# A change to a kernel

A Trainium2 kernel in raw Bass. Each change is traced through the code before it is run; then its result is given, and at the end why.

## The inputs

The reference program's inputs, by name, type and shape:

~~~text
x: float32 [64, 32, 256]
cond_2048: float32 [64, 256]
L0_cond_W_ih: float32 [256, 768]
L0_cond_W_hh: float32 [256, 768]
L0_cond_b_ih: float32 [768]
L0_cond_b_hh: float32 [768]
L0_attn_Wq: float32 [2048, 256]
L0_attn_Wk: float32 [2048, 256]
L0_attn_Wv: float32 [2048, 256]
L0_attn_Wo: float32 [256, 2048]
L0_attn_gq: float32 [128]
L0_attn_gk: float32 [128]
L0_cond2_b: float32 [256]
L0_ffn_w_gate: float32 [1024, 256]
L0_ffn_w_up: float32 [1024, 256]
L0_ffn_w_down: float32 [256, 1024]
L0_ffn_ln_weight: float32 [1024]
L1_cond_W_emb: float32 [256, 512]
L1_cond_b_emb: float32 [512]
L1_cond_g_norm: float32 [256]
L1_cond_W_qkv: float32 [256, 768]
L1_cond_g_q: float32 [16]
L1_cond_g_k: float32 [16]
L1_cond_W_out: float32 [256, 256]
L1_attn_gamma: float32 [256]
L1_attn_Wq: float32 [256, 2048]
L1_attn_Wkv: float32 [256, 256]
L1_attn_Wo: float32 [2048, 256]
L1_ffn_w_fc: float32 [1024, 256]
L1_ffn_w_proj: float32 [256, 1024]
~~~

## The kernel

This version passes the check below. Parts that the changes do not touch are left out, as marked.

~~~python
from contextlib import ExitStack
import numpy as np
import concourse.bass as bass
from concourse import mybir
F32 = mybir.dt.float32
BF16 = mybir.dt.bfloat16
I32 = mybir.dt.int32
ALU = mybir.AluOpType
ACT = mybir.ActivationFunctionType
AX = mybir.AxisListType
P = 128
B, T, D = 64, 32, 256
KD = D // P
H, HD = 16, 128
# ... lines 15 to 17 left out
GB = P // T
NA = 8
BA = B // NA
TA = BA * T
GA = TA // P
HU = H // 2
UNITS = 2 * NA
HT = 4
QK_TILES = HU
V_TILES = H * HD // 512
TILES = QK_TILES
PAIRS = GA * HU // HT
HP = HU // PAIRS
# ... lines 31 to 33 left out
SHRINKS = np.linspace(0.4, 1.0, 16)
NS = len(SHRINKS)
PIECES = 8
# ... lines 37 to 48 left out
        self.sem, self.per_trip, self.n = sem, per_trip, 0
    def raised_by(self, ins):
        self.n += 1
        ins.then_inc(self.sem, 1)
        return ins
    def at(self, trip, n):
        return trip * self.per_trip + n
    def end_trip(self):
        assert self.n == self.per_trip, (self.sem, self.n, self.per_trip)
        self.n = 0
def layers(nc, io, out):
    with ExitStack() as ctx:
# ... lines 61 to 66 left out
        ident = sb("ident", [P, P])
# ... lines 68 to 75 left out
        cols = sb("cols", [P, 18])
        kmask = sb("kmask", [P, 10])
        w_big = sb("w_big", [P, 4, KD * H * HD])
        gru_mem = sb("gru_mem", [P, 2 * H * TA])
        work = sb("work", [P, 13312])
# ... lines 81 to 86 stand in the diff
        up_q = ffn_mem[:, F:2 * F].bitcast(BF16).rearrange("p (k n) -> p k n", k=KD)
        down_q = ffn_mem[:, 2 * F:3 * F].bitcast(BF16).rearrange("p (k n) -> p k n", k=KF)
# ... lines 89 to 95 left out
        stats = sb("stats", [P, 448])
        psum = ctx.enter_context(nc.psum_tensor("psum", [P, 8, 512], F32))
        def bank(b):
            return psum[:, b, :]
        def bank_bf(b):
            return psum[:, b, :].bitcast(BF16)
# ... lines 102 to 105 left out
        GK0, B0, BE0, GN0, GM0, WM0 = 0, 2, 4, 8, 10, 12
# ... lines 107 to 147 left out
        p_rows = work[:, 9728:10240]
        att_t = work[:, 10240:10752].rearrange("p (e i) -> p e i", i=T)
        o_t = gru_mem[:, 0:H * TA].rearrange("p (h n) -> p h n", h=H)
        qk_ms = stats[:, 0:32]
        qk_r = stats[:, 32:64]
        row_max = stats[:, 64:80]
        row_sum = stats[:, 80:96]
        x_t = work[:, 10752:11264].rearrange("p (k n) -> p k n", k=KD)
        y_t = work[:, 11264:11776].rearrange("p (k n) -> p k n", k=KD)
        y_tok = work[:, 11776:12288].rearrange("p (g n) -> p g n", g=GA)
        yq = work[:, 12288:12544].bitcast(BF16)
        yq_t = work[:, 12544:12800].bitcast(BF16).rearrange("p (k n) -> p k n", k=KD)
        sil = work[:, 12800:13312]
        hid = gru_mem[:, 4096:5120]
# ... lines 162 to 165 left out
        y_max, y_scale, gate_a, up_a = (stats[:, 320 + 4 * j:320 + 4 * j + GA] for j in range(4))
        h_ss, h_ms, h_r, h_max, h_rc, h_f, *h_as = (stats[:, 336 + j:337 + j] for j in range(6 + GA))
        w_all = w_big[:, :, :].rearrange("p w n -> p (w n)")
        wq1 = w_all[:, 0:4096].rearrange("p (k n) -> p k n", k=KD)
        wo1 = w_all[:, 4096:8192].rearrange("p (h n) -> p h n", h=H)
        w_qkv = w_all[:, 8192:9728].rearrange("p (k n) -> p k n", k=KD)
        w_out = w_all[:, 9728:10240].rearrange("p (k n) -> p k n", k=KD)
        w_kv = w_all[:, 10752:11520].rearrange("p (k n) -> p k n", k=KD)
# ... lines 174 to 182 stand in the diff
        k_blocks = work[:, 3072:5120].rearrange("p (k b h j) -> p k b h j", k=KD, b=GB, h=HU)
        c_v = work[:, 5120:6144].rearrange("p (g h d) -> p g h d", g=GA, h=H)
        c_q_t = work[:, 6144:6656].rearrange("p (g k n) -> p g k n", g=GA, k=KD)
        c_p = work[:, 6656:7168]
        c_o = work[:, 7168:7424].rearrange("p (k n) -> p k n", k=KD)
        c_att = work[:, 7680:8704].rearrange("p (g e j) -> p g e j", g=GA, j=T)
        x_ms, x_rms = stats[:, 0:GA], stats[:, 4:4 + GA]
        rms_eps = sb("rms_eps", [P, GA])
        head_eps = sb("head_eps", [P, 1])
        picks = sb("picks", [P, 32 + PAIRS - 1])
        NC = GA * 2 * H
        c_ms, c_r, c_tmp = (stats[:, 8 + NC * j:8 + NC * (j + 1)] for j in range(3))
# ... lines 195 to 214 left out
        const_in, gru_in, steps_in, emb_in, raw_in, w5_in, wqk_in, wv_in, wo_in, x_in, x2_out, v_in = \
# ... lines 216 to 220 left out
        raw_sum_on, raw_sum_all, prep_step = tally("raw_sum_on", 0), tally("raw_sum_all", 0), tally("prep_step", 0)
# ... lines 222 to 247 left out
        hid_step = tally("hid_step", 10)
        wb_in, w_out_in, xc_in, xr_in, y_out = (sem(n) for n in ("wb_in", "w_out_in", "xc_in", "xr_in", "y_out"))
        pads_on, w_out_on = tally("pads_on", 0), tally("w_out_on", 0)
# ... lines 251 to 264 left out
        x3_turned, xt2_on, conv2_on, fc_sum, relu_on, h2_on, res_on, pj_sum, y_on = \
            (tally(n, k) for n, k in (
                ("x3_turned", 1), ("xt2_on", 1), ("conv2_on", 2 * T), ("fc_sum", KF), ("relu_on", KF), ("h2_on", KF),
# ... lines 268 to 273 stand in the diff
            if isinstance(c, int) and c == NA - 1:
                return x_c, *(work[:, j * 512:(j + 1) * 512].rearrange("p (k n) -> p k n", k=KD) for j in range(2))
            return x3_buf, x3_t, y3_t
        def wo_out(c, g):
            return bank(g)[:, 0:D] if isinstance(c, int) and c == NA - 1 else bank(3)[:, g * D:(g + 1) * D]
# ... lines 279 to 289 left out
        def _(sp):
# ... lines 291 to 316 left out
            def load_values(unit, chunk, u):
                sp.dma_start(v_tok, v_by_group[:, bass.ds(chunk * GA, GA), u * HU * HD:(u + 1) * HU * HD])\
                    .then_inc(v_in, 16)
# ... lines 320 to 329 left out
            sp.dma_start(w_emb[:], io["W_emb"]).then_inc(emb_in, 16)
# ... lines 331 to 335 left out
            for dst, src in zip(raw, ("w_gate", "w_up", "w_down")):
                sp.dma_start(dst, io[src]).then_inc(raw_in, 16)
            sp.dma_start(x_in_buf, io["x_tok"][:, 0:GA, :]).then_inc(x_in, 16)
# ... lines 339 to 345 stand in the diff
                    sp.wait_ge(x1_on.sem, GA * i)
# ... lines 347 to 361 stand in the diff
            sp.wait_ge(w5_out, 16 * len(W5_PARTS))
            sp.dma_start(w5_back, w5_dram).then_inc(w5_again, 16)
            sp.wait_ge(x2_on.sem, GA * NA)
            sp.dma_start(out[:, GA * (NA - 1):GA * NA, :], x2).then_inc(y_out, 16)
            sp.wait_ge(y_out, 16)
            sp.dma_start(x_r, out[:, 0:GA, :]).then_inc(xr_in, 16)
            def load_c(c):
                sp.wait_ge(xn_on.sem, c)
                sp.dma_start(x_c, out[:, bass.ds(c * GA, GA), :]).then_inc(xc_in, 16)
# ... lines 371 to 389 left out
        def _(pe):
# ... lines 391 to 481 left out
            def turn_squares(unit):
                pe.wait_ge(ss_kept.sem, unit + 1)
                for g in range(GA):
                    mm = pe.transpose(bank(2)[:, TA + g * P:TA + (g + 1) * P], head_ss[:, g * P:(g + 1) * P], ident[:])
                mm.then_inc(ss_turned.sem, 1)
# ... lines 487 to 498 left out
            def outputs(unit):
                pe.wait_ge(p_on.sem, unit + 1)
                pe.wait_ge(v_in, 16 * unit + 16)
                for n in range(PAIRS):
                    g, half = n // 2, n % 2
                    if n >= 2:
                        pe.wait_ge(ot_on.sem, unit * PAIRS + n - 1)
# ... lines 506 to 509 left out
                    mm.then_inc(pv_sum.sem, 1)
# ... lines 511 to 521 stand in the diff
                pe.wait_ge(sil_on.sem, 2 * GA * c + 2 * GA)
# ... lines 523 to 527 left out
            def down(c, g):
                pe.wait_ge(hid_on.sem, 2 * GA * c + 2 * GA)
                pe.wait_ge(hqt_on.sem, GA * c + g + 1)
                if g:
                    pe.wait_ge(x2_on.sem, GA * c + g)
# ... lines 533 to 535 left out
            def turn_x1(c):
# ... lines 537 to 557 stand in the diff
                for g in groups:
                    for h in range(H):
# ... lines 560 to 566 stand in the diff
                qk_tiles(i, 1, (0,))
                turn_squares(2 * i)
# ... lines 569 to 581 left out
                if ffn:
                    pe.wait_ge(ot_on.sem, PAIRS * 2 * i)
# ... lines 584 to 606 left out
                if first:
                    pe.wait_ge(raw_sum_on.sem, 3)
                    pe.wait_ge(v_kept.sem, V_TILES * T // 2)
                    raw_sum_all.raised_by(pe.matmul(bank(7)[:, 0:3], ones[:], abs_sums, start=True, stop=True))
# ... lines 611 to 650 stand in the diff
            for n in range(QK_TILES):
                qk_tiles(0, 0, (n,))
# ... lines 653 to 655 left out
            square_sums(0, 3)
# ... lines 657 to 668 stand in the diff
                        pe.wait_ge(w5_kept.sem, n - 1)
# ... lines 670 to 708 left out
            def cond_project(c, g):
                pe.wait_ge(co_on.sem, GA * c + g + 1)
                for k in range(KD):
                    mm = pe.matmul(bank(c_bank(c) + 1)[:, g * D:(g + 1) * D], c_o[:, k, :], w_out[:, k, :],
                                   start=(k == 0), stop=(k == KD - 1))
                mm.then_inc(cw_sum.sem, 1)
# ... lines 715 to 783 left out
            def chunk1(i, cond, rot, ffn, prep, late):
# ... lines 785 to 860 left out
                if ffn and not cond:
                    pe.wait_ge(y_on.sem, ni)
# ... lines 863 to 872 stand in the diff
            pe.wait_ge(cqkv_kept.sem, 3)
            cond_turn(0, 0)
            cond_scores(0, 0)
# ... lines 876 to 897 stand in the diff
            turn_w5(range(4, 8))
            pe.wait_ge(x2_on.sem, NA * GA)
# ... lines 900 to 907 left out
        def _(act):
            for dst, src in ((w_hh, "W_hh"), (taps, "condT")):
                act.dma_start(dst, io[src]).then_inc(gru_in, 16)
# ... lines 911 to 1009 left out
            def keep_sums(unit):
                act.wait_ge(pick_sum.sem, unit * PAIRS + PAIRS)
                act.activation(head_ss, bank(2)[:, 0:TA], ACT.Identity, bias=head_eps[:]).then_inc(ss_kept.sem, 1)
            def keep_means(unit):
                act.wait_ge(ss_turned.sem, unit + 1)
                if not (isinstance(unit, int) and unit == 0):
                    act.wait_ge(r_on.sem, unit)
                act.activation(qk_ms.rearrange("p (n h o) -> p n o h", n=2 * GA, o=HP),
                               bank(2)[:, TA:2 * TA].rearrange("p (n o x) -> p n o x", n=2 * GA, o=HP)[:, :, :, 0:PAIRS],
                               ACT.Copy).then_inc(ms_on.sem, 1)
# ... lines 1020 to 1029 left out
            def spread_probs(unit):
# ... lines 1031 to 1033 left out
                else:
                    act.wait_ge(pv_sum.sem, unit * PAIRS)
# ... lines 1036 to 1039 left out
            def exps(unit):
                act.wait_ge(z_on.sem, unit + 1)
                act.activation(att, att, ACT.Exp).then_inc(e_on.sem, 1)
            def keep_outputs(unit, u, tiles):
                for n in tiles:
                    g, half = n // 2, n % 2
                    act.wait_ge(pv_sum.sem, unit * PAIRS + n + 1)
                    h0 = u * HU + half * HT
                    act.activation(o_t[:, h0:h0 + HT, g * P:(g + 1) * P],
# ... lines 1049 to 1058 stand in the diff
                    act.wait_ge(hms_on.sem, GA * c + g)
                act.activation(junk, hid, ACT.Square, accum_out=h_ss).then_inc(hss_on.sem, 1)
            def keep_hidden(c, g):
                act.wait_ge(hq_turned.sem, GA * c + g + 1)
                if g:
                    act.wait_ge(down_sum.sem, GA * c + g)
# ... lines 1065 to 1087 stand in the diff
                keep_qk(2 * i + 1, (0,))
                keep_means(2 * i)
# ... lines 1090 to 1122 left out
                else:
                    act.wait_ge(wo_sum.sem, GA * i)
                keep_outputs(2 * i, 0, range(PAIRS))
# ... lines 1126 to 1165 stand in the diff
                    src = bank(2 + n % 2).rearrange("p (j n) -> p j n", j=4)
                    if n < 4:
                        dst = fc_t[:, :, 2 * n * P:(2 * n + 2) * P].rearrange("p k (o n) -> p o k n", o=2)
                        src = src.rearrange("p (o k) n -> p o k n", o=2)
                    else:
                        o, f0 = (n - 4) // 2, 4 * (n % 2)
                        dst = proj_t[:, f0:f0 + 4, o * P:(o + 1) * P]
                    w5_kept.raised_by(act.activation(dst, src, ACT.Copy))
            def row_squares(c):
                act.wait_ge(xc_in, 16 * c + 16)
                for g in range(GA):
                    if not (isinstance(c, int) and c == 0 and g == 0):
                        act.wait_ge(xs_on.sem, GA * c + g)
                    act.activation(square_junk, rows_of(c)[:, g, :], ACT.Square, scale=float(D ** -0.5),
                                   accum_out=x_ms[:, g:g + 1]).then_inc(xs_on.sem, 1)
            def scale_rows(c):
                act.wait_ge(xr_on.sem, c + 1)
                if not (isinstance(c, int) and c == 0):
                    act.wait_ge(xn_turned.sem, c)
                for g in range(GA):
                    ins = act.activation(xn[:, g, :], rows_of(c)[:, g, :], ACT.Copy, scale=x_rms[:, g:g + 1])
                ins.then_inc(xn_on.sem, 1)
# ... lines 1188 to 1222 left out
            def cond_exps(c, g):
                act.wait_ge(cz_on.sem, GA * c + g + 1)
                act.activation(c_att[:, g], c_att[:, g], ACT.Exp).then_inc(ce_on.sem, 1)
            def keep_cond_outputs(c, g):
                act.wait_ge(cpv_sum.sem, GA * c + g + 1)
                if not (isinstance(c, int) and c == 0 and g == 0):
                    act.wait_ge(cw_sum.sem, GA * c + g)
                act.activation(c_o.rearrange("p k n -> p (k n)"), bank(c_bank(c))[:, 0:KD * P], ACT.Copy).then_inc(co_on.sem, 1)
# ... lines 1231 to 1305 left out
            keep_qk(0, range(QK_TILES))
            keep_values(T // 2 - 1, 0)
# ... lines 1308 to 1345 stand in the diff
            keep_w5(range(4, 8))
# ... lines 1347 to 1354 left out
        def _(pool):
# ... lines 1356 to 1408 left out
            def head_rms(unit):
                pool.wait_ge(ms_on.sem, unit + 1)
                if not (isinstance(unit, int) and unit == 0):
                    pool.wait_ge(z_on.sem, unit)
                pool.tensor_tensor(qk_r, qk_ms, minus_half[:, 0:2 * GA * HU], ALU.pow).then_inc(r_on.sem, 1)
# ... lines 1414 to 1429 stand in the diff
                pool.wait_ge(xms_on.sem, c + 1)
                pool.tensor_tensor(x_rms, x_ms, minus_half[:, 0:GA], ALU.pow).then_inc(xr_on.sem, 1)
# ... lines 1432 to 1444 left out
            def chunk1(i, cond, rot, ffn, prep, late):
# ... lines 1446 to 1451 left out
                if ffn:
                    relu_squares(i - 1)
# ... lines 1454 to 1466 stand in the diff
            hidden_rms(NA - 1, 1)
# ... lines 1468 to 1476 left out
        def _(dve):
            def link(ins, step=prep_step, trip=0, fill=None):
                step.raised_by(ins)
                if fill is not None:
                    next(fill, None)
                dve.wait_ge(step.sem, step.at(trip, step.n))
# ... lines 1483 to 1498 left out
            def rsqrt(link_up, y, x, tmp):
                link_up(dve.tensor_scalar(tmp.bitcast(I32), x.bitcast(I32), 1, None, ALU.logical_shift_right))
                link_up(dve.tensor_scalar(y.bitcast(I32), tmp.bitcast(I32), -1.0, float(0x5f3759df), ALU.mult, ALU.add))
                for _ in range(3):
                    link_up(dve.tensor_tensor(tmp, y, y, ALU.mult))
                    link_up(dve.scalar_tensor_tensor(tmp, tmp, -0.5, x, ALU.mult, ALU.mult))
                    link_up(dve.scalar_tensor_tensor(y, tmp, 1.5, y, ALU.add, ALU.mult))
# ... lines 1506 to 1602 left out
            def films():
                dve.wait_ge(film_sum.sem, 1)
                for m in range(4):
                    src = bank(6)[:, m * B:(m + 1) * B]
# ... lines 1607 to 1615 left out
            def ternary():
# ... lines 1617 to 1619 left out
                for j, dst in enumerate((gate_q, up_q, down_q)):
# ... lines 1621 to 1631 stand in the diff
                ulink(dve.tensor_tensor(by_group_t, by_group_t, k_r, ALU.mult))
# ... lines 1633 to 1638 left out
            def soft_out(unit):
# ... lines 1640 to 1649 left out
            def quantise_y(c, flink):
                dve.wait_ge(ytok_on.sem, c + 1)
# ... lines 1652 to 1662 left out
            def hidden(c, g, halves):
                for half in halves:
                    n = 2 * g + half
                    dve.wait_ge(gu_sum.sem, 4 * GA * c + 2 * n + 2)
                    dve.wait_ge(sil_on.sem, 2 * GA * c + n + 1)
# ... lines 1668 to 1675 stand in the diff
                    dve.wait_ge(hq_on.sem, GA * c + g)
                dve.tensor_tensor(hid_w, hid, ln_row, ALU.mult).then_inc(hidw_on.sem, 1)
            def quantise_hidden(c, g, flink):
                dve.wait_ge(hss_on.sem, GA * c + g + 1)
                dve.tensor_scalar(h_ms, h_ss, 1.0 / F, 1e-6, ALU.mult, ALU.add).then_inc(hms_on.sem, 1)
# ... lines 1681 to 1691 left out
            def add_ffn(c, g):
# ... lines 1693 to 1704 stand in the diff
                    link(ins, ffn_step, c)
                def tail_link(ins):
                    link(ins, hid_step, c - 1)
# ... lines 1708 to 1725 left out
                if ffn:
                    dve.wait_ge(x_in, 16 * c + 16)
                    if tail:
                        dve.wait_ge(x2_on.sem, GA * c)
# ... lines 1730 to 1733 left out
                soft_out(2 * i + 1)
# ... lines 1735 to 1757 stand in the diff
                return tab.unsqueeze(1).broadcast_to([P, n, T])
            def film_rows(c, clink):
# ... lines 1760 to 1762 left out
                for j, op in ((0, ALU.mult), (1, ALU.add)):
                    for k in range(KD):
                        src = bank(4)[:, k * TA:(k + 1) * TA] if j == 0 else xn_t[:, k, :]
# ... lines 1766 to 1845 left out
            def chunk1(i, cond, rot, ffn, prep, late):
# ... lines 1847 to 1899 left out
                if ffn and not cond:
                    dve.wait_ge(y_out, 16 * ni + 16)
                    dve.wait_ge(pj_sum.sem, ni + 1)
                    dve.tensor_tensor(y_buf.rearrange("p g n -> p (g n)"), bank(6),
                                      ffn1(ni)[0].rearrange("p g n -> p (g n)"), ALU.add).then_inc(y_on.sem, 1)
# ... lines 1905 to 1908 left out
                if rot:
                    r_step.end_trip()
# ... lines 1911 to 1922 stand in the diff
                link(ins, ffn_step, NA - 1)
            def hlink(ins):
                link(ins, hid_step, NA - 1)
# ... lines 1926 to 1955 stand in the diff
            ffn_step.end_trip()
# ... lines 1957 to 1970 left out
    scale = np.float32(HD ** -0.5)
# ... lines 1972 to 2025 left out
    io = {n[3:]: nc.dram_tensor(n, v.shape, F32, kind="ExternalInput").ap() for n, v in arrays.items()}
# ... lines 2027 to 2030 left out
~~~

## The check

Each version is built for the chip and then run in the instruction-level simulator with its race detector on. The run must end, and the outputs must be finite and agree with the reference within bounds. A version can fail by a data race, a semaphore race, a deadlock, NaN or inf, wrong values, a read of memory that it has not written, or a refusal by the build. The simulator fills memory that was never written with NaN and refuses most reads of bytes that still belong to an earlier tile. The race detector takes semaphore waits and drains, with what follows from them, as order. Queue order serves between TensorE's matmuls and transposes, except in the row-tile case below; on another engine it does not order a compute instruction's write after an earlier compute instruction's read, whatever the distance. It also counts as data races, when nothing orders them, two engines on one PSUM bank and 32-partition quadrant, reads included; two matmuls from different row tiles of one tiling mode into one bank and quadrant; and two Pool instructions in which different Q7 cores both read or both write the same 16 partitions, the cores being counted from each operand's start partition. A wait on an engine's compute instruction covers its earlier compute instructions. Most reads of SBUF or PSUM bytes last written under another tensor's name are refused, padding included.

## Change 1, to the kernel above

~~~diff
--- before.py
+++ after.py
@@ -81,6 +81,7 @@
         probs_t = sb("probs_t", [P, H, P])
         x_res = sb("x_res", [P, 2 * GA, D])
         x_in_buf, x1 = x_res[:, 0:GA, :], x_res[:, GA:2 * GA, :]
+        x1_late = w_big[:, 2, 3328:3840].rearrange("p (g n) -> p g n", g=GA)
         x2 = w_big[:, 2, 2048:2560].rearrange("p (g n) -> p g n", g=GA)
         ffn_mem = sb("ffn_mem", [P, 4 * F])
         gate_q = ffn_mem[:, 0:F].bitcast(BF16).rearrange("p (k n) -> p k n", k=KD)
@@ -174,9 +175,9 @@
         o1_t = w_all[:, 11520:15616].rearrange("p (h n) -> p h n", h=H)
         y_buf = w_all[:, 15616:16128].rearrange("p (g n) -> p g n", g=GA)
         square_junk = w_emb[:, 0:D]
-        first_rows = work[:, 9216:9728].rearrange("p (g n) -> p g n", g=GA)
         x_c, x_r = x_in_buf, x1
         xn = work[:, 0:512].rearrange("p (g n) -> p g n", g=GA)
+        first_rows = xn
         xn_t = work[:, 512:1024].rearrange("p (k n) -> p k n", k=KD)
         c_qk = work[:, 1024:2048].rearrange("p (g n) -> p g n", g=GA)
         c_sq = work[:, 2048:3072].rearrange("p (g n) -> p g n", g=GA)
@@ -268,6 +269,20 @@
                 ("res_on", 1), ("pj_sum", 1), ("y_on", 1)))
         c_step, r_step = tally("c_step", 24), tally("r_step", 9)
         block = ctx.enter_context(nc.Block())
+        def x1_of(c):
+            return x1_late if isinstance(c, int) and c == NA - 2 else x1
+        def x1_bank(c):
+            return bank(3) if isinstance(c, int) and c >= NA - 2 else bank(7)
+        def y_bank(c):
+            return bank(2) if isinstance(c, int) and c == NA - 1 else bank(6)
+        def yq_bank(c):
+            return bank_bf(3) if isinstance(c, int) and c == NA - 1 else bank_bf(7)
+        def gu_bank(c, n):
+            return 2 if isinstance(c, int) and c == NA - 1 and n % 2 else 6
+        def sil_of(c, n):
+            return p_rows if isinstance(c, int) and c == NA - 1 and n % 2 else sil
+        def gu_free(c, n):
+            return 2 * GA * c + (n - 1 if isinstance(c, int) and c == NA - 1 else n)
         def rows_of(c):
             return first_rows if isinstance(c, int) and c == 0 else x_c
         def ffn1(c):
@@ -339,7 +354,7 @@
             def store_x2(c):
                 sp.wait_ge(x2_on.sem, GA * c + GA)
                 sp.dma_start(out[:, bass.ds(GA * c, GA), :], x2).then_inc(x2_out, 16)
-            def chunk(i, tail, ffn, more):
+            def chunk(i, tail, ffn):
                 if tail:
                     store_x2(i - 2)
                 if ffn:
@@ -347,15 +362,28 @@
                     sp.dma_start(x_in_buf, io["x_tok"][:, bass.ds(GA * i, GA), :]).then_inc(x_in, 16)
                 sp.wait_ge(pv_sum.sem, 2 * PAIRS * i + PAIRS)
                 load_values(2 * i + 1, i, 1)
-                if more:
-                    sp.wait_ge(pv_sum.sem, 2 * PAIRS * i + 2 * PAIRS)
-                    load_values(2 * i + 2, i + 1, 0)
-            chunk(0, False, False, True)
-            chunk(1, False, True, True)
+                sp.wait_ge(pv_sum.sem, 2 * PAIRS * i + 2 * PAIRS)
+                load_values(2 * i + 2, i + 1, 0)
+            def last_chunk(i):
+                for dst, src in ((w_qkv, "W_qkv"), (w_kv, "W_kv")):
+                    sp.dma_start(dst, io[src]).then_inc(wb_in, 16)
+                sp.dma_start(w_out, io["W_out"]).then_inc(w_out_in, 16)
+                sp.wait_ge(x2_out, 16)
+                sp.dma_start(first_rows, out[:, 0:GA, :]).then_inc(xc_in, 16)
+                sp.wait_ge(x1_on.sem, GA * i)
+                sp.dma_start(x_in_buf, io["x_tok"][:, GA * i:GA * i + GA, :]).then_inc(x_in, 16)
+                store_x2(i - 2)
+                sp.wait_ge(pv_sum.sem, 2 * PAIRS * i + PAIRS)
+                load_values(2 * i + 1, i, 1)
+                sp.wait_ge(proj_sum.sem, UNITS * TILES)
+                for dst, src in ((wq1, "Wq1"), (wo1, "Wo1")):
+                    sp.dma_start(dst, io[src]).then_inc(wb_in, 16)
+                store_x2(i - 1)
+            chunk(0, False, False)
+            chunk(1, False, True)
             with sp.Fori(0, NA - 3) as last:
-                chunk(last + 2, True, True, True)
-            chunk(NA - 1, True, True, False)
-            store_x2(NA - 2)
+                chunk(last + 2, True, True)
+            last_chunk(NA - 1)
             sp.wait_ge(x1_on.sem, NA * GA)
             sp.wait_ge(xn_on.sem, 1)
             sp.dma_start(x_c, out[:, GA:2 * GA, :]).then_inc(xc_in, 16)
@@ -511,11 +539,11 @@
             def gate_up(c, n):
                 g, half = n // 2, n % 2
                 for j, w in ((0, gate_q), (1, up_q)):
-                    if n:
-                        pe.wait_ge((sil_on, hid_on)[j].sem, 2 * GA * c + n)
+                    if gu_free(c, n) > 2 * GA * c if isinstance(c, int) else n:
+                        pe.wait_ge((sil_on, hid_on)[j].sem, gu_free(c, n))
                     for k in range(KD):
-                        mm = pe.matmul(bank(6 + j), yq_t[:, k, g * P:(g + 1) * P], w[:, k, half * 512:(half + 1) * 512],
-                                       start=(k == 0), stop=(k == KD - 1))
+                        mm = pe.matmul(bank(gu_bank(c, n) + j), yq_t[:, k, g * P:(g + 1) * P],
+                                       w[:, k, half * 512:(half + 1) * 512], start=(k == 0), stop=(k == KD - 1))
                     mm.then_inc(gu_sum.sem, 1)
             def down_turn(c, g):
                 pe.wait_ge(hq_on.sem, GA * c + g + 1)
@@ -537,21 +565,21 @@
                 pe.wait_ge(x1_on.sem, GA * c + GA)
                 for k in range(KD):
                     for g in range(GA):
-                        mm = pe.transpose(bank(7)[:, k * TA + g * P:k * TA + (g + 1) * P],
-                                          x1[:, g, k * P:(k + 1) * P], ident[:])
+                        mm = pe.transpose(x1_bank(c)[:, k * TA + g * P:k * TA + (g + 1) * P],
+                                          x1_of(c)[:, g, k * P:(k + 1) * P], ident[:])
                 mm.then_inc(x1_turned.sem, 1)
             def turn_y(c):
                 pe.wait_ge(conv_on.sem, 2 * T * c + 2 * T)
                 for g in range(GA):
                     for k in range(KD):
-                        mm = pe.transpose(bank(6)[:, (g * KD + k) * P:(g * KD + k + 1) * P],
+                        mm = pe.transpose(y_bank(c)[:, (g * KD + k) * P:(g * KD + k + 1) * P],
                                           y_t[:, k, g * P:(g + 1) * P], ident[:])
                 mm.then_inc(y_turned.sem, 1)
             def turn_yq(c):
                 pe.wait_ge(yq_on.sem, c + 1)
                 for k in range(KD):
                     for g in range(GA):
-                        mm = pe.transpose(bank_bf(7)[:, k * TA + g * P:k * TA + (g + 1) * P],
+                        mm = pe.transpose(yq_bank(c)[:, k * TA + g * P:k * TA + (g + 1) * P],
                                           yq[:, g * D + k * P:g * D + (k + 1) * P], ident_bf[:])
                 mm.then_inc(yq_turned.sem, 1)
             def residual(c, groups):
@@ -560,7 +588,7 @@
                         mm = pe.matmul(wo_out(c, g), o_t[:, h, g * P:(g + 1) * P],
                                        w_big[:, 3, h * D:(h + 1) * D], start=(h == 0), stop=(h == H - 1))
                     mm.then_inc(wo_sum.sem, 1)
-            def chunk(i, tail, ffn, more):
+            def chunk(i, tail, ffn):
                 c = i - 1
                 first = isinstance(i, int) and i == 0
                 scores(2 * i, 0, first)
@@ -611,40 +639,71 @@
                     emb()
                 for n in range(PAIRS):
                     scores(2 * i + 1, n, False)
-                    if more:
-                        qk_tiles(i + 1, 0, (n,))
+                    qk_tiles(i + 1, 0, (n,))
                     if n == 0:
                         turn_squares(2 * i + 1)
-                    if more and n == 2:
+                    if n == 2:
                         square_sums(2 * i + 2, 0)
-                if more:
-                    qk_tiles(i + 1, 0, (4,))
-                    square_sums(2 * i + 2, 1)
+                qk_tiles(i + 1, 0, (4,))
+                square_sums(2 * i + 2, 1)
                 if ffn:
                     turn_y(c)
-                if more:
-                    qk_tiles(i + 1, 0, (5, 6))
-                    square_sums(2 * i + 2, 2)
-                    qk_tiles(i + 1, 0, (7,))
+                qk_tiles(i + 1, 0, (5, 6))
+                square_sums(2 * i + 2, 2)
+                qk_tiles(i + 1, 0, (7,))
                 outputs(2 * i + 1)
-                if more:
-                    square_sums(2 * i + 2, 3)
+                square_sums(2 * i + 2, 3)
                 if ffn:
                     turn_yq(c)
                     pe.wait_ge(yqt_on.sem, c + 1)
                     gate_up(c, 0)
-                if not more:
-                    gate_up(c, 1)
-                    gate_up(c, 2)
-                    gate_up(c, 3)
-                    pe.wait_ge(ot_on.sem, PAIRS * UNITS)
-                    pe.wait_ge(proj_kept.sem, UNITS * TILES)
-                    residual(i, (0,))
-                    down_turn(c, 0)
-                    down(c, 0)
-                    residual(i, (1,))
-                    down_turn(c, 1)
-                    down(c, 1)
+            def last_chunk(i):
+                c = i - 1
+                u, v = 2 * i, 2 * i + 1
+                turn_squares(u)
+                scores(u, 0, False)
+                gate_up(c - 1, 1)
+                scores(u, 1, False)
+                pe.wait_ge(ot_on.sem, PAIRS * u)
+                pe.wait_ge(x1_on.sem, GA * c)
+                residual(c, (0,))
+                scores(u, 2, False)
+                gate_up(c - 1, 2)
+                scores(u, 3, False)
+                residual(c, (1,))
+                gate_up(c - 1, 3)
+                qk_tiles(i, 1, (0, 1, 2))
+                square_sums(v, 0)
+                turn_x1(c)
+                qk_tiles(i, 1, (3,))
+                down_turn(c - 1, 0)
+                qk_tiles(i, 1, (4,))
+                square_sums(v, 1)
+                down(c - 1, 0)
+                qk_tiles(i, 1, (5,))
+                down_turn(c - 1, 1)
+                qk_tiles(i, 1, (6,))
+                square_sums(v, 2)
+                down(c - 1, 1)
+                qk_tiles(i, 1, (7,))
+                outputs(u)
+                square_sums(v, 3)
+                scores(v, 0, False)
+                turn_squares(v)
+                for n in range(1, PAIRS):
+                    scores(v, n, False)
+                turn_y(c)
+                turn_yq(c)
+                pe.wait_ge(yqt_on.sem, c + 1)
+                gate_up(c, 0)
+                outputs(v)
+                gate_up(c, 1)
+                pe.wait_ge(ot_on.sem, PAIRS * UNITS)
+                pe.wait_ge(proj_kept.sem, UNITS * TILES)
+                residual(i, (0,))
+                gate_up(c, 2)
+                residual(i, (1,))
+                gate_up(c, 3)
             pe.wait_ge(wqk_in, 16 * 2)
             pe.wait_ge(h_kept.sem, T + 1)
             pe.wait_ge(const_on.sem, 8)
@@ -657,12 +716,12 @@
             value_tiles(T // 2 - 1, 1)
             pe.wait_ge(v_kept.sem, V_TILES * T // 2 - 2)
             pe.wait_ge(wo_in, 16)
-            chunk(0, False, False, True)
+            chunk(0, False, False)
             pe.wait_ge(ternary_on.sem, 3)
-            chunk(1, False, True, True)
+            chunk(1, False, True)
             with pe.Fori(0, NA - 3) as last:
-                chunk(last + 2, True, True, True)
-            chunk(NA - 1, True, True, False)
+                chunk(last + 2, True, True)
+            last_chunk(NA - 1)
             def turn_w5(tiles):
                 for n in tiles:
                     if n >= 2:
@@ -863,10 +922,14 @@
                     pj(ni, range(GA))
             c = NA - 1
             turn_rows(0)
+            turn_x1(c)
+            down_turn(c - 1, 0)
+            down(c - 1, 0)
+            down_turn(c - 1, 1)
             pe.wait_ge(wb_in, 16 * 4)
             pe.wait_ge(xnt_on.sem, 1)
             cond_qk(0)
-            turn_x1(c)
+            down(c - 1, 1)
             pe.wait_ge(cqkv_kept.sem, 1)
             cond_qk(1)
             cond_v()
@@ -876,22 +939,22 @@
             cond_turn(0, 1)
             turn_y(c)
             cond_scores(0, 1)
-            turn_yq(c)
             pe.wait_ge(w_out_on.sem, 1)
             cond_outputs(0, 0)
+            turn_yq(c)
+            cond_project(0, 0)
             pe.wait_ge(yqt_on.sem, c + 1)
+            pe.wait_ge(x2_on.sem, GA * c)
             gate_up(c, 0)
-            cond_project(0, 0)
+            gate_up(c, 1)
             cond_outputs(0, 1)
-            gate_up(c, 1)
+            gate_up(c, 2)
             cond_project(0, 1)
-            gate_up(c, 2)
             gate_up(c, 3)
+            down_turn(c, 0)
+            down(c, 0)
             pe.wait_ge(w5_again, 16)
-            turn_w5(range(0, 2))
-            down_turn(c, 0)
-            turn_w5(range(2, 4))
-            down(c, 0)
+            turn_w5(range(0, 4))
             turn_rows(1)
             down_turn(c, 1)
             down(c, 1)
@@ -1049,10 +1112,10 @@
                                    bank(4 + n % 2).rearrange("p (h n) -> p h n", h=HT), ACT.Copy).then_inc(ot_on.sem, 1)
             def silu(c, n):
                 act.wait_ge(gu_sum.sem, 4 * GA * c + 2 * n + 1)
-                if n:
-                    act.wait_ge(hid_on.sem, 2 * GA * c + n)
+                if gu_free(c, n) > 2 * GA * c if isinstance(c, int) else n:
+                    act.wait_ge(hid_on.sem, gu_free(c, n))
                 g = n // 2
-                act.activation(sil, bank(6), ACT.Silu, scale=gate_a[:, g:g + 1]).then_inc(sil_on.sem, 1)
+                act.activation(sil_of(c, n), bank(gu_bank(c, n)), ACT.Silu, scale=gate_a[:, g:g + 1]).then_inc(sil_on.sem, 1)
             def hidden_squares(c, g):
                 act.wait_ge(hid_on.sem, 2 * GA * c + 2 * g + 2)
                 if g:
@@ -1065,23 +1128,15 @@
                 act.activation(hq_t.rearrange("p f n -> p (f n)"), bank_bf(6), ACT.Copy).then_inc(hqt_on.sem, 1)
             def keep_x1(c):
                 act.wait_ge(x1_turned.sem, c + 1)
-                act.activation(x_t.rearrange("p k n -> p (k n)"), bank(7), ACT.Copy).then_inc(xt_on.sem, 1)
+                act.activation(x_t.rearrange("p k n -> p (k n)"), x1_bank(c), ACT.Copy).then_inc(xt_on.sem, 1)
             def keep_y(c):
                 act.wait_ge(y_turned.sem, c + 1)
-                act.activation(y_tok.rearrange("p g n -> p (g n)"), bank(6), ACT.Copy).then_inc(ytok_on.sem, 1)
+                act.activation(y_tok.rearrange("p g n -> p (g n)"), y_bank(c), ACT.Copy).then_inc(ytok_on.sem, 1)
             def keep_yq(c):
                 act.wait_ge(yq_turned.sem, c + 1)
-                act.activation(yq_t.rearrange("p k n -> p (k n)"), bank_bf(7)[:, 0:KD * TA], ACT.Copy)\
+                act.activation(yq_t.rearrange("p k n -> p (k n)"), yq_bank(c)[:, 0:KD * TA], ACT.Copy)\
                     .then_inc(yqt_on.sem, 1)
-            def load_layer1():
-                act.wait_ge(proj_sum.sem, UNITS * TILES)
-                act.wait_ge(ss_turned.sem, UNITS)
-                act.wait_ge(x2_out, 16)
-                act.dma_start(first_rows, out[:, 0:GA, :]).then_inc(xc_in, 16)
-                act.dma_start(w_out, io["W_out"]).then_inc(w_out_in, 16)
-                for dst, src in ((w_qkv, "W_qkv"), (w_kv, "W_kv"), (wq1, "Wq1"), (wo1, "Wo1")):
-                    act.dma_start(dst, io[src]).then_inc(wb_in, 16)
-            def chunk(i, tail, ffn, more):
+            def chunk(i, tail, ffn):
                 c = i - 1
                 first = isinstance(i, int) and i == 0
                 take_scores(2 * i, 0)
@@ -1126,40 +1181,65 @@
                 keep_sums(2 * i + 1)
                 for n in range(PAIRS):
                     take_scores(2 * i + 1, n)
-                    if more:
-                        keep_qk(2 * i + 2, (n,))
+                    keep_qk(2 * i + 2, (n,))
                     if n == 0:
                         keep_means(2 * i + 1)
-                if not more:
-                    load_layer1()
-                if more:
-                    keep_qk(2 * i + 2, (4,))
+                keep_qk(2 * i + 2, (4,))
                 if ffn:
                     keep_y(c)
-                if more:
-                    keep_qk(2 * i + 2, (5,))
+                keep_qk(2 * i + 2, (5,))
                 exps(2 * i + 1)
-                if more:
-                    keep_qk(2 * i + 2, (6,))
+                keep_qk(2 * i + 2, (6,))
                 spread_probs(2 * i + 1)
-                if more:
-                    keep_qk(2 * i + 2, (7,))
+                keep_qk(2 * i + 2, (7,))
                 keep_outputs(2 * i + 1, 1, range(PAIRS))
-                if more:
-                    keep_sums(2 * i + 2)
+                keep_sums(2 * i + 2)
                 if ffn:
                     keep_yq(c)
                     silu(c, 0)
-                if not more:
-                    silu(c, 1)
-                    hidden_squares(c, 0)
-                    silu(c, 2)
-                    silu(c, 3)
-                    hidden_squares(c, 1)
-                    row_squares(0)
-                    keep_hidden(c, 0)
-                    scale_rows(0)
-                    keep_hidden(c, 1)
+            def last_chunk(i):
+                c = i - 1
+                u, v = 2 * i, 2 * i + 1
+                keep_means(u)
+                take_scores(u, 0)
+                silu(c - 1, 1)
+                take_scores(u, 1)
+                hidden_squares(c - 1, 0)
+                take_scores(u, 2)
+                silu(c - 1, 2)
+                take_scores(u, 3)
+                silu(c - 1, 3)
+                keep_qk(v, (0, 1))
+                hidden_squares(c - 1, 1)
+                exps(u)
+                keep_qk(v, (2,))
+                keep_x1(c)
+                keep_qk(v, (3,))
+                spread_probs(u)
+                keep_hidden(c - 1, 0)
+                keep_qk(v, (4, 5))
+                keep_hidden(c - 1, 1)
+                keep_qk(v, (6, 7))
+                act.wait_ge(wo_sum.sem, GA * i)
+                keep_outputs(u, 0, range(PAIRS))
+                keep_sums(v)
+                take_scores(v, 0)
+                keep_means(v)
+                for n in range(1, PAIRS):
+                    take_scores(v, n)
+                row_squares(0)
+                keep_y(c)
+                exps(v)
+                keep_yq(c)
+                spread_probs(v)
+                scale_rows(0)
+                silu(c, 0)
+                keep_outputs(v, 1, range(PAIRS))
+                silu(c, 1)
+                hidden_squares(c, 0)
+                silu(c, 2)
+                silu(c, 3)
+                hidden_squares(c, 1)
             def keep_w5(tiles):
                 for n in tiles:
                     act.wait_ge(w5_turned.sem, n + 1)
@@ -1308,38 +1388,39 @@
             keep_sums(0)
             keep_values(T // 2 - 1, 1)
             act.wait_ge(shr_err.sem, 3 * PIECES)
-            chunk(0, False, False, True)
-            chunk(1, False, True, True)
+            chunk(0, False, False)
+            chunk(1, False, True)
             with act.Fori(0, NA - 3) as last:
-                chunk(last + 2, True, True, True)
-            chunk(NA - 1, True, True, False)
+                chunk(last + 2, True, True)
+            last_chunk(NA - 1)
             c = NA - 1
             act.wait_ge(pads_on.sem, 2)
+            keep_x1(c)
+            keep_hidden(c - 1, 0)
+            keep_hidden(c - 1, 1)
             keep_cond_qk(0, 0, 1)
-            keep_x1(c)
             keep_cond_qk(0, 1, 2)
             keep_cond_v(0)
             keep_cond_turned(0, 0)
             keep_cond_turned(0, 1)
+            cond_exps(0, 0)
             keep_y(c)
-            cond_exps(0, 0)
+            spread_cond_probs(0, 0)
+            keep_cond_outputs(0, 0)
             keep_yq(c)
-            spread_cond_probs(0, 0)
+            cond_exps(0, 1)
             row_squares(1)
-            cond_exps(0, 1)
-            keep_cond_outputs(0, 0)
+            spread_cond_probs(0, 1)
             silu(c, 0)
-            spread_cond_probs(0, 1)
+            silu(c, 1)
             keep_cond_outputs(0, 1)
-            silu(c, 1)
             hidden_squares(c, 0)
             silu(c, 2)
             silu(c, 3)
             hidden_squares(c, 1)
             scale_rows(1)
-            keep_w5(range(0, 2))
             keep_hidden(c, 0)
-            keep_w5(range(2, 4))
+            keep_w5(range(0, 4))
             keep_hidden(c, 1)
             apply_norm(0)
             act.wait_ge(x2_on.sem, NA * GA)
@@ -1414,16 +1495,12 @@
             def hidden_rms(c, g):
                 pool.wait_ge(hms_on.sem, GA * c + g + 1)
                 pool.tensor_tensor(h_r, h_ms, minus_half[:, 0:1], ALU.pow).then_inc(hr_on.sem, 1)
-            def chunk(i, tail, ffn, more):
+            def chunk(i, tail, ffn):
                 head_rms(2 * i)
                 if tail:
                     hidden_rms(i - 2, 0)
                     hidden_rms(i - 2, 1)
                 head_rms(2 * i + 1)
-                if not more:
-                    hidden_rms(i - 1, 0)
-                    row_rms(0)
-                    hidden_rms(i - 1, 1)
             def row_rms(c):
                 pool.wait_ge(xs_on.sem, GA * c + GA)
                 pool.tensor_tensor(x_ms, x_ms, rms_eps[:], ALU.add).then_inc(xms_on.sem, 1)
@@ -1454,13 +1531,18 @@
             pool.wait_ge(rest_pool.sem, (PIECES - 1) * REST + REST_END[1])
             pool.memset(probs_t[:], 0.0).then_inc(pads_on.sem, 1)
             times_scale(PIECES - 1)
-            chunk(0, False, False, True)
-            chunk(1, False, True, True)
+            chunk(0, False, False)
+            chunk(1, False, True)
             with pool.Fori(0, NA - 3) as last:
-                chunk(last + 2, True, True, True)
-            chunk(NA - 1, True, True, False)
+                chunk(last + 2, True, True)
+            head_rms(UNITS - 2)
+            hidden_rms(NA - 3, 0)
+            hidden_rms(NA - 3, 1)
+            row_rms(0)
+            hidden_rms(NA - 2, 0)
             pool.wait_ge(pv_sum.sem, UNITS * PAIRS)
             pads_on.raised_by(pool.memset(c_v, 0.0))
+            hidden_rms(NA - 2, 1)
             cond_squares(0)
             hidden_rms(NA - 1, 0)
             row_rms(1)
@@ -1621,11 +1703,17 @@
                     link(dve.tensor_scalar(raw[j], raw[j], cols[:, WM0 + 3 + j:WM0 + 4 + j], MAGIC, ALU.mult, ALU.add))
                     link(dve.tensor_scalar(raw[j], raw[j], MAGIC, 1.0, ALU.subtract, ALU.min))
                     ternary_on.raised_by(dve.tensor_scalar(dst.rearrange("p a b -> p (a b)"), raw[j], -1.0, None, ALU.max))
+            def head_rms(unit):
+                dve.wait_ge(ms_on.sem, unit + 1)
+                rsqrt(link, qk_r, qk_ms, stats[:, 96:128])
             def soft_in(unit):
                 def ulink(ins):
                     link(ins, soft_step, unit)
                 dve.wait_ge(s_on.sem, unit * PAIRS + PAIRS)
-                dve.wait_ge(r_on.sem, unit + 1)
+                if isinstance(unit, int) and unit == UNITS - 1:
+                    head_rms(unit)
+                else:
+                    dve.wait_ge(r_on.sem, unit + 1)
                 q_r, k_r = (qk_r.rearrange("p (g s h) -> p g s h", g=GA, s=2)[:, :, s, :].unsqueeze(3)
                             .broadcast_to([P, GA, HU, T]) for s in range(2))
                 by_group, by_group_t = (ap.rearrange("p (g h) j -> p g h j", g=GA) for ap in (att, att_t))
@@ -1668,8 +1756,8 @@
                     if g and half == 0:
                         dve.wait_ge(hss_on.sem, GA * c + g)
                         dve.wait_ge(hidw_on.sem, GA * c + g)
-                    dve.scalar_tensor_tensor(hid[:, half * 512:(half + 1) * 512], bank(7), up_a[:, g:g + 1], sil,
-                                             ALU.mult, ALU.mult).then_inc(hid_on.sem, 1)
+                    dve.scalar_tensor_tensor(hid[:, half * 512:(half + 1) * 512], bank(gu_bank(c, n) + 1), up_a[:, g:g + 1],
+                                             sil_of(c, n), ALU.mult, ALU.mult).then_inc(hid_on.sem, 1)
             def weigh(c, g):
                 dve.wait_ge(hid_on.sem, 2 * GA * c + 2 * g + 2)
                 if g:
@@ -1693,12 +1781,12 @@
                 dve.wait_ge(down_sum.sem, GA * c + g + 1)
                 if g == 0 and not (isinstance(c, int) and c == 0):
                     dve.wait_ge(x2_out, 16 * c)
-                dve.scalar_tensor_tensor(x2[:, g, :], bank(7)[:, 0:D], h_as[g], x1[:, g, :], ALU.mult, ALU.add)\
+                dve.scalar_tensor_tensor(x2[:, g, :], bank(7)[:, 0:D], h_as[g], x1_of(c)[:, g, :], ALU.mult, ALU.add)\
                     .then_inc(x2_on.sem, 1)
             def add_attention(c, g):
                 dve.wait_ge(wo_sum.sem, GA * c + GA)
-                dve.tensor_tensor(x1[:, g, :], wo_out(c, g), x_in_buf[:, g, :], ALU.add).then_inc(x1_on.sem, 1)
-            def chunk(i, tail, ffn, more):
+                dve.tensor_tensor(x1_of(c)[:, g, :], wo_out(c, g), x_in_buf[:, g, :], ALU.add).then_inc(x1_on.sem, 1)
+            def chunk(i, tail, ffn):
                 c = i - 1
                 first = isinstance(i, int) and i == 0
                 def flink(ins):
@@ -1735,23 +1823,51 @@
                 if ffn:
                     quantise_y(c, flink)
                     ffn_step.end_trip()
-                if not more:
-                    def hlink(ins):
-                        link(ins, hid_step, c)
-                    hidden(c, 0, (0, 1))
-                    weigh(c, 0)
-                    quantise_hidden(c, 0, hlink)
-                    hidden(c, 1, (0, 1))
-                    weigh(c, 1)
-                    dve.wait_ge(w_out_in, 16)
-                    for k in range(KD):
-                        diagonal = w_out[:, k, k * P:(k + 1) * P]
-                        ins = dve.tensor_tensor(diagonal, diagonal, ident[:], ALU.add)
-                    w_out_on.raised_by(ins)
-                    quantise_hidden(c, 1, hlink)
-                    hid_step.end_trip()
-                    add_ffn(c, 0)
-                    add_ffn(c, 1)
+            def last_chunk(i):
+                c = i - 1
+                u, v = 2 * i, 2 * i + 1
+                def flink(ins):
+                    link(ins, ffn_step, c)
+                def tail_link(ins):
+                    link(ins, hid_step, c - 1)
+                def hlink(ins):
+                    link(ins, hid_step, c)
+                def conv1(lags):
+                    conv(c, lags, x_t, y_t, xt_on, 1, conv_on, cols[:, B0:B0 + KD])
+                hidden(c - 1, 0, (0, 1))
+                weigh(c - 1, 0)
+                hidden(c - 1, 1, (0,))
+                soft_in(u)
+                quantise_hidden(c - 1, 0, tail_link)
+                hidden(c - 1, 1, (1,))
+                weigh(c - 1, 1)
+                dve.wait_ge(x_in, 16 * c + 16)
+                for g in range(GA):
+                    add_attention(c, g)
+                soft_out(u)
+                quantise_hidden(c - 1, 1, tail_link)
+                hid_step.end_trip()
+                conv1(range(0, 12))
+                add_ffn(c - 1, 0)
+                conv1(range(12, 22))
+                add_ffn(c - 1, 1)
+                conv1(range(22, T))
+                soft_in(v)
+                quantise_y(c, flink)
+                ffn_step.end_trip()
+                soft_out(v)
+                hidden(c, 0, (0, 1))
+                weigh(c, 0)
+                quantise_hidden(c, 0, hlink)
+                hidden(c, 1, (0,))
+                dve.wait_ge(x_in, 16 * NA)
+                dve.wait_ge(x2_on.sem, GA * c)
+                for g in range(GA):
+                    add_attention(i, g)
+                hidden(c, 1, (1,))
+                weigh(c, 1)
+                quantise_hidden(c, 1, hlink)
+                hid_step.end_trip()
             def by_sequence(ap):
                 return ap.rearrange("p (b t) -> p b t", t=T)
             def of_step(tab, n):
@@ -1911,12 +2027,12 @@
             errors(PIECES - 1, 2)
             dve.wait_ge(w5_on.sem, PIECES - 1)
             piece_out(PIECES - 1)
-            chunk(0, False, False, True)
-            chunk(1, False, True, True)
-            chunk(2, True, True, True)
+            chunk(0, False, False)
+            chunk(1, False, True)
+            chunk(2, True, True)
             with dve.Fori(0, NA - 4) as last:
-                chunk(last + 3, True, True, True)
-            chunk(NA - 1, True, True, False)
+                chunk(last + 3, True, True)
+            last_chunk(NA - 1)
             def clink(ins):
                 link(ins, c_step, 0)
             def flink(ins):
@@ -1926,30 +2042,36 @@
             def conv1(lags):
                 conv(NA - 1, lags, x_t, y_t, xt_on, 1, conv_on, cols[:, B0:B0 + KD])
             c = NA - 1
+            conv1(range(0, 6))
             film_rows(0, clink)
-            dve.wait_ge(x_in, 16 * NA)
-            dve.wait_ge(x2_on.sem, GA * c)
-            for g in range(GA):
-                add_attention(c, g)
-            conv1(range(0, 8))
+            add_ffn(c - 1, 0)
+            conv1(range(6, 9))
+            add_ffn(c - 1, 1)
+            dve.wait_ge(w_out_in, 16)
+            for k in range(KD):
+                diagonal = w_out[:, k, k * P:(k + 1) * P]
+                ins = dve.tensor_tensor(diagonal, diagonal, ident[:], ALU.add)
+            w_out_on.raised_by(ins)
+            conv1(range(9, 12))
             cond_rms(0, clink)
             dve.wait_ge(pads_on.sem, 2)
             cond_norm(0, 0, clink)
             cond_norm(0, 1, clink)
-            conv1(range(8, T))
+            conv1(range(12, 26))
             cond_soft_in(0, 0, clink)
-            quantise_y(c, flink)
+            conv1(range(26, T))
             cond_soft_out(0, 0, clink)
             cond_soft_in(0, 1, clink)
+            quantise_y(c, flink)
             cond_soft_out(0, 1, clink)
             hidden(c, 0, (0, 1))
             weigh(c, 0)
             quantise_hidden(c, 0, hlink)
             hidden(c, 1, (0, 1))
             weigh(c, 1)
-            quantise_hidden(c, 1, hlink)
             layer_norm(0, clink)
             c_step.end_trip()
+            quantise_hidden(c, 1, hlink)
             film_rows(1, lambda ins: link(ins, c_step, 1))
             add_ffn(c, 0)
             add_ffn(c, 1)
~~~

### Trace

**1. Hunks in order.**
- Declarations: `x1_late` = `w_big[:, 2, 3328:3840]`. `first_rows` moves from `work[9216:9728]` to `xn` = `work[0:512]`.
- Helpers: `x1_of`, `x1_bank`, `y_bank`, `yq_bank`, `gu_bank`, `sil_of` and `gu_free` select banks 2, 3, 6 and 7 and `p_rows`/`sil`.
- SP: `more` is dropped. `last_chunk` loads `w_qkv`, `w_kv`, `w_out`, `first_rows`, `x_in_buf`, `wq1` and `wo1` (wb_in, w_out_in, xc_in, x_in) and stores x2.
- PE: `gate_up`, `turn_x1`, `turn_y` and `turn_yq` use the helpers. A new `last_chunk` follows, and the tail is reordered.
- ACT: `silu`, `keep_x1`, `keep_y` and `keep_yq` use the helpers. `load_layer1` is removed. `last_chunk` puts `row_squares(0)` before `exps(v)`. The tail is reordered.
- Pool: for the last chunk, of the `head_rms` calls only `head_rms(UNITS - 2)` remains; `row_rms(0)` follows `hidden_rms(NA-3, 1)`.
- DVE: a new `head_rms` uses `rsqrt` on `qk_ms`, `qk_r` and `stats[:, 96:128]`, called in `soft_in(UNITS - 1)`. `last_chunk` and the tail are new.

**2. Constants.** B=64, so BA=8, TA=256, GA=2, NA=8, UNITS=16, HU=8, PAIRS=2*8/4=4. In the last chunk i=7, c=6, c-1=5, u=14, v=15.

**3. x1 buffers.** Does chunk 7's `add_attention(i, g)` overwrite an x1 row still needed? Chunk 5 used `x1`; chunk 6 uses `x1_late`, since c == NA - 2 is the integer 6. Before writing chunk 7, DVE runs `dve.wait_ge(x2_on.sem, GA * c)`, value 12, which counts `add_ffn(0..5)`. The last reader of chunk 5's x1 is done. `x1_late` is flat 11520:12032, clear of w_kv (10752:11520) and x2 (10240:10752). It overlaps `o1_t`, whose writers belong to the later layer; those lines are partly omitted.

**4. x_in.** Before the last chunk the count is 16*7. `dve.wait_ge(x_in, 16 * c + 16)` needs 112, which is met. SP then waits x1_on >= 14, which `add_attention(6, ·)` gives, and loads chunk 7, making 128. DVE's `x_in, 16 * NA` is 128. This chain has no cycle.

**5. Hang in the last chunk?** PE `down(5, 1)` waits x2_on >= 11. DVE gives it through `add_ffn(5, 0)` after `conv1(range(0, 12))`, which needs xt_on from `keep_x1(6)`. ACT reaches that after `exps(14)`, and PE runs `turn_x1(6)` before `down_turn(5, 0)`. SP's `store_x2(5)` waits x2_on >= 12, available before `outputs(15)` needs values. For unit 15, DVE does `soft_in(v)`, then `quantise_y`; ACT has `keep_y(c)` before `exps(v)`, and PE has `turn_y(c)` before `turn_yq(c)`. No cycle appears here.

**6. r_on counts.** ACT `keep_means(15)` waits r_on >= 15. Pool's `head_rms` for units 0..14 gives exactly 15. `soft_in(15)` no longer waits for r_on >= 16, so the missing sixteenth increment starves nobody in the printed lines.

**7. DVE `head_rms(15)` itself.** `rsqrt(link, ...)` has 2 + 3*3 = 11 linked instructions, each followed by a wait on prep_step. Same-engine reads after writes are covered. The operands are [P, 32] fp32, with bitcasts to I32 for the shift, which is the existing helper's form. It reads `qk_ms` at the first shift, and again as `x` in each of three `scalar_tensor_tensor(tmp, tmp, -0.5, x, ...)`.

**8. Who else writes qk_ms bytes meanwhile?** `qk_ms = stats[:, 0:32]`, while `x_ms, x_rms = stats[:, 0:GA], stats[:, 4:4 + GA]`. So x_ms is columns 0:2 and x_rms columns 4:6, both inside qk_ms. ACT in the last chunk runs:

`for n in range(1, PAIRS): take_scores(v, n)`
`row_squares(0)`

`row_squares(0)` writes `accum_out=x_ms[:, g:g + 1]`. Its waits are `act.wait_ge(xc_in, 16 * c + 16)`, value 16, and, for g=1 only, its own xs_on >= 1. Does either imply that DVE has finished `head_rms(15)`?

xc_in reaches 16 from the SP load of `first_rows`. SP issues that near the start of `last_chunk` after `sp.wait_ge(x2_out, 16)`, met by chunk 0's store. Nothing from unit 15 is in that chain.

**9. Could an omitted ACT wait close it?** DVE enters `head_rms(15)` only after `dve.wait_ge(s_on.sem, unit * PAIRS + PAIRS)`, value 64, which requires the last `take_scores(15, 3)`. Any wait inside `take_scores` that precedes its increment therefore cannot depend on DVE's later reads. Between that call and `row_squares(0)` there is nothing. The whole of `row_squares` is printed. `keep_y(c)` and `exps(v)`, whose z_on wait would order the two engines, come after it.

The reverse order is absent too: DVE waits on s_on and ms_on, not xs_on. ACT writes `stats[:, 0:1]` and `[:, 1:2]` while DVE reads `stats[:, 0:32]`, with no order. The engines are independent processors that only semaphores order, as the Trainium skill says in its architecture overview. This is an unordered write against a read.

**10. Pool adds to it.** `row_rms(0)` waits xs_on >= 2, then rewrites x_ms and writes x_rms, columns 4:6, still without a wait on z_on = 16 or on prep_step. Its preceding `head_rms(14)` waits only z_on >= 14. These writes also meet DVE's reads. Formerly Pool's `head_rms(15)` came before `row_rms(0)` in its queue, and ACT reached `row_squares(0)` after unit 15's `exps`.

**11. Remaining places.** `sil_of` for odd n of c=7 uses `p_rows`, and unit 15's use of that row buffer is over by the tail. `gu_free(7, n)` gives 28, 28, 29, 30 for n=0..3. For two alternating bank pairs, waiting on the use before last is the proper distance. `first_rows` = `work[0:512]` is loaded while layer 0 runs; the owners of that range before line 148 are omitted, so nothing is claimed there. `scale_rows(0)` now works in place over `xn`, element for element at the same addresses. hid_step is ended for trips 5, 6 and 7 in turn, and each trip has both `quantise_hidden` calls.

**12. Weighing.** Buffers, counts and wait chains that could be checked close. The moved `row_squares(0)` against the new DVE `head_rms(15)` on `stats[:, 0:2]` does not. It is a missing order on every schedule and is met inside the last chunk, before any output can be compared. It might also corrupt the head scales, but the race detector should report first. The forecast is a data race.

Verdict before the run: it fails with a data race (chance of passing: 4 in 100).

### Result

The version failed with a data race.

~~~text
RaceCondition: Single-core race (core 0)
READ(stats) without proper synchronization with prior op WRITE(stats) which is Activation instruction #1135, but this READ is only synchronized with Activation instructions through #1134.
Prior Instruction I-5776 : ACT Activation wait:S[xc_in]>=16 out=[dt.float32@w_emb_set:[[1024, 128], [1, 256]], dt.float32@stats_set:[[448, 128], [1, 1]]] in=[dt.float32@work_set:[[13312, 128], [1, 256]], 0, 0.0625, 0] func=ActivationFunctionType.Square  update:S[xs_on]++1
Current Instruction I-8689 : DVE TensorScalarPtr wait:S[ms_on]>=16 out=[dt.int32@stats_set+96:[[448, 128], [1, 32]]] in=[dt.int32@stats_set:[[448, 128], [1, 32]], 1] op0=AluOpType.logical_shift_right reverse0=False op1=AluOpType.bypass reverse1=False apply_transpose=False is_tensor_scalar_addr=False is_scalar_tensor_tensor=False is_tensor_tensor_scan=False negate_second_output=False  update:S[prep_step]++1
~~~

## Trying a fix

Steps 8 and 9 found it: I-5776 is `row_squares(0)` writing `stats[:, 0:1]`, and I-8689 is the first shift of `head_rms(15)`. The repair must put `exps(v)`, with its wait for z_on 16, ahead; this also covers the `row_rms(0)` of step 10.

~~~diff
--- before.py
+++ after.py
@@ -1228,7 +1228,7 @@
                 for n in range(1, PAIRS):
                     take_scores(v, n)
-                row_squares(0)
                 keep_y(c)
                 exps(v)
+                row_squares(0)
                 keep_yq(c)
                 spread_probs(v)
~~~

DVE raises z_on for unit 15 after its head scales are made, so ACT now writes `x_ms` behind every read of `qk_ms`, and Pool follows through xs_on. DVE's `soft_in(v)` needs nothing from `row_squares(0)`, so no cycle arises, and counts stay the same. What remains is a second fault hidden behind the first, in the reordered tail or on left-out owners of `work[0:512]` and `stats[:, 96:128]`. The printed bank waits close, which makes a pass likely. Chance of passing: 77 in 100.

The patched version passed the check.

The run confirms that the race is gone, with no fault behind it in the simulator; the patched version was not run on a chip. The patch is a cure, and gives up the place of `row_squares(0)` ahead of `keep_y(c)` and `exps(v)` in ACT's queue, where it could run beside DVE's `soft_in(v)`. "must put `exps(v)`" is too strong: a z_on wait for 16 before `row_squares(0)` would also serve. That z_on comes after the head scales, and that all bank waits close, rests partly on left-out lines.

## Why change 1 failed

The deciding rule is the check's own: a write to SBUF bytes and another engine's access to the same bytes need an order from semaphore waits or drains. Before the change, Pool's `head_rms` read `qk_ms`, and DVE waited for its r_on in `soft_in`; ACT's `exps` waited for z_on ahead of `row_squares(0)`.

A chip could be harmed: `rsqrt` reads `qk_ms` four times, and a token row's mean square landing in columns 0 or 1 would replace a head mean. Not run there.

The trace in hindsight. Steps 8 and 9 decided it, and they hold.

Step 11 is false in "`gu_free(7, n)` gives 28, 28, 29, 30": 2*2*7 + n - 1 gives 27, 28, 29, 30. The 27 fails the `> 28` guard, and so does the 28, so only n=2 and n=3 wait there.

Step 11's claims on `p_rows` being free and on trip 7 of hid_step being ended rest on left-out lines.

Step 10's second fault, Pool's `row_rms(0)` writing `x_ms` and `x_rms` inside `qk_ms`, stands in the failing code but is not the pair reported. The patched version orders it too, through xs_on. Its pass also settles, for the simulator, the doubts about deadlock and `first_rows`.

To carry over. When a computation moves to another engine, or a step is hoisted past an old wait, list every view of the scratch tensor by column range. For each overlap between two engines in which at least one side writes, find the wait or drain that orders the two.
